# A change to a kernel

A Trainium2 kernel in raw Bass. Each change is traced through the code before it is run; then its result is given, and at the end why.

## The inputs

The reference program's inputs, by name, type and shape:

~~~text
dense_ctx: float32 [2048, 16]
ids: int32 [2048, 39]
tbl_0: float32 [1250, 16]
tbl_1: float32 [1250, 16]
tbl_2: float32 [1250, 16]
tbl_3: float32 [1250, 16]
tbl_4: float32 [1250, 16]
tbl_5: float32 [1000, 16]
tbl_6: float32 [1250, 16]
tbl_7: float32 [1000, 16]
tbl_8: float32 [125000, 16]
tbl_9: float32 [1250, 16]
tbl_10: float32 [1250, 16]
tbl_11: float32 [1250, 16]
tbl_12: float32 [125000, 16]
tbl_13: float32 [1250, 16]
tbl_14: float32 [125000, 16]
tbl_15: float32 [1250, 16]
tbl_16: float32 [1000, 16]
tbl_17: float32 [12500, 16]
tbl_18: float32 [125000, 16]
tbl_19: float32 [12500, 16]
tbl_20: float32 [125000, 16]
tbl_21: float32 [12500, 16]
tbl_22: float32 [125000, 16]
tbl_23: float32 [1000, 16]
tbl_24: float32 [1000, 16]
tbl_25: float32 [12500, 16]
tbl_26: float32 [1000, 16]
tbl_27: float32 [1250, 16]
tbl_28: float32 [125000, 16]
tbl_29: float32 [125000, 16]
tbl_30: float32 [125000, 16]
tbl_31: float32 [1250, 16]
tbl_32: float32 [1000, 16]
tbl_33: float32 [1250, 16]
tbl_34: float32 [12500, 16]
tbl_35: float32 [1250, 16]
tbl_36: float32 [125000, 16]
tbl_37: float32 [1000, 16]
tbl_38: float32 [1250, 16]
W_top1: float32 [208, 512]
b_top1: float32 [512]
W_top2: float32 [512, 256]
b_top2: float32 [256]
W_top3: float32 [256, 1]
L0_rec_W0: float32 [1521, 128]
L0_rec_W1: float32 [2496, 128]
~~~

## The kernel

This version passes the check below.

~~~python
from contextlib import ExitStack
import numpy as np
import concourse.bass as bass
from concourse import mybir
B, F, D = 2048, 39, 16
L, H = 128, 64
DENSE = 16
M1, M2 = 512, 256
MLP_COLS = 512
TILE = 128
TILES = B // TILE
DQ = 4
CHUNK = DQ * TILE
Q = D // DQ
GF = 10
FP = 4 * GF
R0 = 3
ROWS0 = R0 * F
PAIRS0 = [(b, v) for b in range(4) for v in range(2) if 6 * b + 3 * v < (F + 1) // 2]
A1, J1, T1, V1 = 8, 16, 5, 4
N0 = len(PAIRS0)
WAYS0 = ["ff", "ff", "fd", "d"]
WAYS1 = ["ppfd"] * T1
GROUPS = [("B", b, w) for b, w in enumerate(WAYS0)] + [("O", t, w) for t, w in enumerate(WAYS1)]
LAST_GROUPS = GROUPS[4:]
FIRST_O, LAST_B = 4, 3
NG = len(GROUPS)
AHEAD = 3
ZRING = 4
COPIES = [("xs", 0, 1, 4), ("a", 0, 3, 5), ("a", 1, 4, 6), ("v", 0, 6, 8), ("v", 1, 7, 9), ("v", 2, 8, 10), ("v", 3, 8, 10)]
LAST_COPIES = [(kind, v, min(before, NG - 2), min(step, NG - 1)) for kind, v, before, step in COPIES if kind == "v"]
NC = len(COPIES)
C_FIRST = 3 + NC
GATHERS = [{4: 1, 5: 2, 6: 1, 7: 2, 8: 4}, {4: 2, 5: 3, 6: 4}, {4: 1, 5: 2, 6: 1, 7: 2, 8: 4}, {4: 1, 5: 2, 6: 1, 7: 2, 8: 4}]
EARLY = sum(GATHERS[2].values()) + sum(GATHERS[3].values())
H_AFTER = 6
assert EARLY + sum(GATHERS[0].values()) + sum(GATHERS[1].values()) == F
assert [len(w) for w in WAYS0] == [sum(b == k for b, _ in PAIRS0) for k in range(4)] and all(len(w) == V1 for w in WAYS1)
assert NG * Q % ZRING == 0 and NG % AHEAD == 0 and NC * Q % 2 == 0
def part_row(p, f):
    return 32 * (f // GF) + GF * p + f % GF
def rows0(b, v):
    return min(R0, (F + 1) // 2 - 6 * b - 3 * v) * F
def rows1(t):
    return min(A1, -(-(F - t) // T1)) * J1
def rows_of(group):
    kind, b, ways = group
    return rows1(b) if kind == "O" else min(rows0(b, v) for v in range(len(ways)))
def has(group, way):
    return way is None or ("d" in group[2] and len(group[2]) > 1 if way == "both" else way in group[2])
def count_at(i, q, j, way=None, groups=GROUPS):
    n = lambda gs: sum(has(g, way) for g in gs)
    return i * (n(GROUPS) * Q) + (n(GROUPS[:4]) + n(GROUPS) * q + n(groups[:j]))
def copy_at(i, q, k):
    return i * (NC * Q) + (C_FIRST + NC * q + k)
def groups_of(q, last):
    return LAST_GROUPS if last and q == Q - 1 else GROUPS
def copies_of(q, last):
    return COPIES if not last or q < Q - 2 else LAST_COPIES if q == Q - 2 else []
def run_ahead(i, q, last):
    at = [(i, q, j, groups_of(q, last)) for j in range(AHEAD, len(groups_of(q, last)))]
    if q < Q - 1:
        return at + [(i, q + 1, j, groups_of(q + 1, last)) for j in range(AHEAD)]
    return at if last else at + [(i + 1, 0, j, GROUPS) for j in range(AHEAD)]
def build(nc, ids, tables, sel_x, sel_h, w0a, w0b, w1, dense_t, wt1a, wt1b, wt2, wt3, b1, b2, out):
    f32, f32r, bf16, i32 = mybir.dt.float32, mybir.dt.float32r, mybir.dt.bfloat16, mybir.dt.int32
    ALU, ACT = mybir.AluOpType, mybir.ActivationFunctionType
    ctx = ExitStack()
    with ctx:
        sb = lambda name, shape, dt: ctx.enter_context(nc.sbuf_tensor(name, shape, dt))
        sem = lambda name: ctx.enter_context(nc.semaphore(name))
        selx = sb("selx", [128, sel_x.shape[1]], bf16)
        selh0 = sb("selh0", [128, V1 * 128], f32)
        selh = sb("selh", [128, V1 * 128], f32r)
        w0 = sb("w0", [ROWS0, N0, L], f32)
        w0t = sb("w0t", [ROWS0, N0, L], f32)
        w1s = sb("w1s", [128, T1, V1, L], f32)
        w0h, w0l = sb("w0h", [ROWS0, N0, L], f32r), sb("w0l", [ROWS0, N0, L], f32r)
        w1h, w1l = sb("w1h", [128, T1, V1, L], f32r), sb("w1l", [128, T1, V1, L], f32r)
        wt1a_s = sb("wt1a_s", [H + DENSE, M1], f32)
        wt1b_s = sb("wt1b_s", [L, M1], f32)
        wt2_s = sb("wt2_s", [128, M1 // 128, M2], f32)
        wt3_s = sb("wt3_s", [128, M2 // 128], f32)
        b1_s = sb("b1_s", [128, M1 // 128], f32)
        b2_s = sb("b2_s", [128, M2 // 128], f32)
        ids_a = sb("ids_a", [128, EARLY], i32)
        ids_b = sb("ids_b", [128, F - EARLY], i32)
        emb = sb("emb", [128, FP, D], f32)
        rest = sb("rest", [128, FP, D], f32)
        parts = sb("parts", [128, D, 128], bf16)
        xs = sb("xs", [128, Q, CHUNK], bf16)
        aa = sb("aa", [ROWS0, 2, CHUNK], f32)
        hh = sb("hh", [128, CHUNK], f32r)
        vv = sb("vv", [128, 2, V1, CHUNK], f32)
        zz = sb("zz", [128, ZRING, V1 - 1, CHUNK], f32)
        zh = sb("zh", [128, ZRING, 3, CHUNK], f32r)
        zl = sb("zl", [128, ZRING, 3, CHUNK], f32r)
        sum0 = sb("sum0", [H, CHUNK], f32)
        sum1 = sb("sum1", [128, CHUNK], f32)
        half0 = sb("half0", [H, CHUNK // 2], f32)
        half1 = sb("half1", [128, CHUNK // 2], f32)
        feat0 = sb("feat0", [H + DENSE, B], f32)
        feat1 = sb("feat1", [L, B], f32)
        m1, m2 = zz[:, :, 0, :], zz[:, 0:M2 // 128, 1, :]
        ys = sb("ys", [1, B], f32)
        ps = lambda name: ctx.enter_context(nc.psum_tensor(name, [128, 512], f32))
        spread = [ps(f"spread{k}") for k in range(AHEAD)]
        copied = [ps(f"copied{k}") for k in range(2)]
        cur0, cur1, mlp = ps("cur0"), ps("cur1"), ps("mlp")
        mlp_banks = [*spread, copied[0], copied[1], cur1]
        consts_in, w1_in, mlp_in = sem("consts_in"), sem("w1_in"), sem("mlp_in")
        ida_in, idb_in = sem("ida_in"), sem("idb_in")
        gathers_begun = sem("gathers_begun")
        rows_a_in, rows_b_in = sem("rows_a_in"), sem("rows_b_in")
        zeroed = sem("zeroed")
        weights_ready = sem("weights_ready")
        w0_high, w0_split, w1_high, w1_split = sem("w0_high"), sem("w0_split"), sem("w1_high"), sem("w1_split")
        high_split = sem("high_split")
        low_split = sem("low_split")
        copies_made, copies_taken = sem("copies_made"), sem("copies_taken")
        spreads_made, products_made = sem("spreads_made"), sem("products_made")
        bank_read = sem("bank_read")
        high_p, high_d = sem("high_p"), sem("high_d")
        low_p, low_d = sem("low_p"), sem("low_d")
        groups_done = sem("groups_done")
        h_high, h_ready = sem("h_high"), sem("h_ready")
        sums_made = sem("sums_made")
        folds_made = sem("folds_made")
        m1_done, m1_relu, m2_done, m2_relu = sem("m1_done"), sem("m1_relu"), sem("m2_done"), sem("m2_relu")
        y_done, y_taken = sem("y_done"), sem("y_taken")
        out_sent = sem("out_sent")
        CONSTS, MLPS = 4, 7
        SELA = 0
        SELB = SELA + 2 * ROWS0
        SELO = SELB + 4 * ROWS0
        SELI = SELO + T1 * 128
        as_bf16 = lambda bank: bank[:, :].bitcast(bf16)
        by_field = lambda x: x[:, :, :].rearrange("s (g r) d -> s g r d", g=4)
        ring = lambda i, q, j: count_at(0, q, j) % ZRING
        bank_of = lambda i, q, j: count_at(0, q, j) % AHEAD
        def part(p):
            return parts[:, :, :].rearrange("s d (g r) -> s g r d", g=4)[:, :, GF * p:GF * p + GF, :]
        with nc.Block() as block:
            @block.sync
            def _(sp):
                sp.dma_start(ids_a[:, :], ids[0:TILE, 0:EARLY]).then_inc(ida_in, 16)
                sp.dma_start(ids_b[:, :], ids[0:TILE, EARLY:F]).then_inc(idb_in, 16)
                sp.dma_start(w0[:, :, :], w0a).then_inc(consts_in, 16)
                sp.dma_start(w0t[:, :, :], w0b).then_inc(consts_in, 16)
                sp.dma_start(selx[:, :], sel_x).then_inc(consts_in, 16)
                sp.dma_start(selh0[:, :], sel_h).then_inc(consts_in, 16)
                sp.dma_start(w1s[:, :, :, :], w1).then_inc(w1_in, 16)
                sp.dma_start(feat0[H:H + DENSE, :], dense_t).then_inc(mlp_in, 16)
                sp.dma_start(wt1a_s[:, :], wt1a).then_inc(mlp_in, 16)
                sp.dma_start(wt1b_s[:, :], wt1b).then_inc(mlp_in, 16)
                sp.dma_start(wt2_s[:, :, :], wt2).then_inc(mlp_in, 16)
                sp.dma_start(wt3_s[:, :], wt3).then_inc(mlp_in, 16)
                sp.dma_start(b1_s[:, :], b1).then_inc(mlp_in, 16)
                sp.dma_start(b2_s[:, :], b2).then_inc(mlp_in, 16)
                sp.wait_ge(rows_a_in, 16 * EARLY)
                sp.dma_start(ids_a[:, :], ids[TILE:2 * TILE, 0:EARLY]).then_inc(ida_in, 16)
                sp.wait_ge(rows_b_in, 16 * (F - EARLY))
                sp.dma_start(ids_b[:, :], ids[TILE:2 * TILE, EARLY:F]).then_inc(idb_in, 16)
                with sp.Fori(0, TILES - 1) as i:
                    sp.wait_ge(rows_a_in, i * (16 * EARLY) + 2 * 16 * EARLY)
                    sp.dma_start(ids_a[:, :], ids[bass.ds(i * TILE + 2 * TILE, TILE), 0:EARLY]).then_inc(ida_in, 16)
                    sp.wait_ge(rows_b_in, i * (16 * (F - EARLY)) + 2 * 16 * (F - EARLY))
                    sp.dma_start(ids_b[:, :], ids[bass.ds(i * TILE + 2 * TILE, TILE), EARLY:F]).then_inc(idb_in, 16)
                sp.wait_ge(idb_in, 16 * (TILES + 1))
                sp.wait_ge(y_taken, B // MLP_COLS + 1)
                sp.dma_start(out, ys[:, :]).then_inc(out_sent, 16)
                sp.wait_ge(out_sent, 16)
            @block.gpsimd
            def _(pool):
                def gather(t, first, end):
                    for f in range(first, end):
                        if f in (0, EARLY):
                            pool.wait_ge(idb_in if f else ida_in, t * 16 + 16)
                            pool.sem_inc(gathers_begun, 1)
                        at = ids_b[:, f - EARLY:f - EARLY + 1] if f >= EARLY else ids_a[:, f:f + 1]
                        nc.gpsimd.indirect_dma_start(emb[:, f, :], None, tables[f],
                                                     bass.IndirectOffsetOnAxis(ap=at, axis=0)).then_inc(rows_b_in if f >= EARLY else rows_a_in, 16)
                def split_rests(t):
                    pool.wait_ge(high_split, t * 2 + 1)
                    nc.gpsimd.tensor_tensor(by_field(rest), by_field(emb), part(0), ALU.subtract).then_inc(low_split, 1)
                    pool.wait_ge(high_split, t * 2 + 2)
                    nc.gpsimd.tensor_tensor(part(2), by_field(rest), part(1), ALU.subtract).then_inc(low_split, 1)
                def fold(t, sums, half, feat, rows, ready, done):
                    pool.wait_ge(sums_made, ready)
                    nc.gpsimd.tensor_tensor(half[0:rows, :], sums[0:rows, 0:CHUNK // 2], sums[0:rows, CHUNK // 2:CHUNK],
                                            ALU.add).then_inc(folds_made, 1)
                    pool.wait_ge(folds_made, done - 1)
                    nc.gpsimd.tensor_tensor(feat[0:rows, bass.ds(t * TILE, TILE)], half[0:rows, 0:TILE],
                                            half[0:rows, TILE:2 * TILE], ALU.add).then_inc(folds_made, 1)
                def fold0(t):
                    fold(t, sum0, half0, feat0, H, t * 8 + 7, t * 4 + 3)
                def fold1(t):
                    fold(t, sum1, half1, feat1, L, t * 8 + 10, t * 4 + 5)
                def rests(i, q, j, groups):
                    group = groups[j]
                    n, rows, z = group[2].count("p"), rows_of(group), ring(i, q, j)
                    if n:
                        pool.wait_ge(high_p, count_at(i, q, j, "p", groups) + 1)
                        nc.gpsimd.tensor_tensor(zl[0:rows, z, 0:n, :], zz[0:rows, z, 0:n, :],
                                                zh[0:rows, z, 0:n, :].bitcast(f32), ALU.subtract).then_inc(low_p, 1)
                def slot(i, q, last=False):
                    f = (EARLY if q < 2 else 0) + (sum(GATHERS[q - 1].values()) if q % 2 else 0)
                    for n, at in enumerate(run_ahead(i, q, last)):
                        rests(*at)
                        if q == 3 and n == 0:
                            fold0(i)
                        more = GATHERS[q].get(n + AHEAD, 0)
                        if more and not last:
                            gather(i + (1 if q < 2 else 2), f, f + more)
                            f += more
                    if q == 1 and not last:
                        split_rests(i + 1)
                    if q == 3:
                        fold1(i)
                nc.gpsimd.memset(emb[:, F:FP, :], 0.0).then_inc(folds_made, 1)
                nc.gpsimd.memset(parts[:, :, :], 0.0).then_inc(zeroed, 1)
                gather(0, 0, F)
                split_rests(0)
                gather(1, 0, EARLY)
                for j in range(AHEAD):
                    rests(0, 0, j, GROUPS)
                with pool.Fori(0, TILES - 1) as i:
                    for q in range(Q):
                        slot(i, q)
                for q in range(Q):
                    slot(TILES - 1, q, last=True)
            @block.scalar
            def _(act):
                def split_parts(t):
                    act.wait_ge(rows_a_in, t * (16 * EARLY) + 16 * EARLY)
                    act.wait_ge(rows_b_in, t * (16 * (F - EARLY)) + 16 * (F - EARLY))
                    nc.scalar.activation(part(0), by_field(emb), ACT.Copy).then_inc(high_split, 1)
                    act.wait_ge(low_split, t * 2 + 1)
                    nc.scalar.activation(part(1), by_field(rest), ACT.Copy).then_inc(high_split, 1)
                def take(kind, k, c, bank, chunk):
                    act.wait_ge(copies_made, c + 1)
                    if kind == "xs":
                        to, of = xs[:, chunk % Q, :], as_bf16(copied[bank])[:, 0:CHUNK]
                    elif kind == "a":
                        to, of = aa[:, k, :], copied[bank][0:ROWS0, :]
                    else:
                        to, of = vv[:, chunk % 2, k, :], copied[bank][:, :]
                    nc.scalar.activation(to, of, ACT.Copy).then_inc(copies_taken, 1)
                def h_rounded(n_done):
                    act.wait_ge(groups_done, n_done)
                    nc.scalar.activation(hh[H:L, :], cur0[H:L, :], ACT.Relu).then_inc(h_high, 1)
                def rounded(group, u, z, bank):
                    n, rows = group[2].count("p"), rows_of(group)
                    if n or "d" in group[2]:
                        act.wait_ge(products_made, u + 1)
                    if n:
                        nc.scalar.activation(zh[0:rows, z, 0:n, :], zz[0:rows, z, 0:n, :], ACT.Copy).then_inc(high_p, 1)
                    if "d" in group[2]:
                        nc.scalar.activation(zh[0:rows, z, 2, :], spread[bank][0:rows, :], ACT.Copy).then_inc(high_d, 1)
                def slot_rounded(i, q, j, groups):
                    rounded(groups[j], count_at(i, q, j), ring(i, q, j), bank_of(i, q, j))
                def slot(i, q, last=False):
                    for n, at in enumerate(run_ahead(i, q, last)):
                        slot_rounded(*at)
                        for k, (kind, v, _, step) in enumerate(copies_of(q, last)):
                            if step != n + AHEAD:
                                continue
                            if kind == "a" and v == 0:
                                act.wait_ge(products_made, count_at(i, q, LAST_B) + 1)
                            if kind == "v" and v == 0:
                                act.wait_ge(products_made, count_at(i, q, 0))
                            take(kind, v, copy_at(i, q, k), copy_at(0, q, k) % 2, q + (1 if kind == "v" else 2))
                        if n + AHEAD == H_AFTER and groups_of(q, last) is GROUPS:
                            act.wait_ge(copies_made, copy_at(i, q, 0))
                            h_rounded(count_at(i, q, LAST_B) + 1)
                    if q == 1 and not last:
                        act.wait_ge(copies_made, copy_at(i, 1, 0) + 1)
                        split_parts(i + 1)
                act.wait_ge(weights_ready, 1)
                nc.scalar.activation(w0h[:, :, :], w0[:, :, :], ACT.Copy).then_inc(w0_high, 1)
                act.wait_ge(w1_in, 16)
                nc.scalar.activation(w1h[:, :, :, :], w1s[:, :, :, :], ACT.Copy).then_inc(w1_high, 1)
                act.wait_ge(zeroed, 1)
                split_parts(0)
                take("xs", 0, 0, 0, 0)
                take("a", 0, 1, 1, 0)
                take("a", 1, 2, 0, 0)
                take("xs", 0, 3, 1, 1)
                for b in range(4):
                    rounded(GROUPS[b], b, b % ZRING, b % AHEAD)
                h_rounded(4)
                act.wait_ge(products_made, 4)
                for k, (kind, v, _, _) in list(enumerate(COPIES))[1:]:
                    take(kind, v, 3 + k, (3 + k) % 2, 0)
                for j in range(AHEAD):
                    slot_rounded(0, 0, j, GROUPS)
                with act.Fori(0, TILES - 1) as i:
                    for q in range(Q):
                        slot(i, q)
                for q in range(Q):
                    slot(TILES - 1, q, last=True)
                act.wait_ge(mlp_in, 16 * MLPS)
                act.sem_inc(y_taken, 1)
                with act.Fori(0, B // MLP_COLS) as c:
                    for m in range(M1 // 128):
                        act.wait_ge(m1_done, c * (M1 // 128) + (m + 1))
                        nc.scalar.activation(m1[:, m, :], mlp_banks[m][:, :], ACT.Relu, bias=b1_s[:, m:m + 1]).then_inc(m1_relu, 1)
                    for m in range(M2 // 128):
                        act.wait_ge(m2_done, c * (M2 // 128) + (m + 1))
                        nc.scalar.activation(m2[:, m, :], mlp_banks[4 + m][:, :], ACT.Relu, bias=b2_s[:, m:m + 1]).then_inc(m2_relu, 1)
                    act.wait_ge(y_done, c + 1)
                    nc.scalar.activation(ys[0:1, bass.ds(c * MLP_COLS, MLP_COLS)], mlp[0:1, :], ACT.Copy).then_inc(y_taken, 1)
            @block.vector
            def _(dve):
                def product(group, u, z, bank, taken, chunk, reads):
                    kind, b, ways = group
                    rows = rows_of(group)
                    dve.wait_ge(spreads_made, u + 1)
                    dve.wait_ge(copies_taken, taken)
                    other = aa[0:rows, :, :] if kind == "B" else vv[0:rows, chunk % 2, :, :]
                    n = len(ways) - ways.count("d")
                    if n:
                        one = spread[bank][0:rows, :].unsqueeze(1).to_broadcast([rows, n, CHUNK])
                        last = nc.vector.tensor_tensor(zz[0:rows, z, 0:n, :], one, other[:, 0:n, :], ALU.mult)
                    if "d" in ways:
                        if n:
                            last.then_inc(bank_read, 1)
                            dve.wait_ge(bank_read, reads)
                        last = nc.vector.tensor_tensor(spread[bank][0:rows, :], spread[bank][0:rows, :], other[:, n, :], ALU.mult)
                    last.then_inc(products_made, 1)
                def rest_of(group, number, z, bank):
                    rows = rows_of(group)
                    if "d" in group[2]:
                        dve.wait_ge(high_d, number + 1)
                        nc.vector.tensor_tensor(zl[0:rows, z, 2, :], spread[bank][0:rows, :], zh[0:rows, z, 2, :].bitcast(f32),
                                                ALU.subtract).then_inc(low_d, 1)
                def h_rest(number):
                    dve.wait_ge(h_high, number)
                    nc.vector.scalar_tensor_tensor(out=hh[0:H, :], in0=cur0[H:L, :], scalar=0.0, in1=hh[H:L, :].bitcast(f32),
                                                   op0=ALU.max, op1=ALU.subtract).then_inc(h_ready, 1)
                def add_up(sums, cur, rows, first, free, inc):
                    if first:
                        if free is not None:
                            dve.wait_ge(folds_made, free)
                        nc.vector.tensor_scalar(sums[0:rows, :], cur[0:rows, :], 0.0, None, ALU.max).then_inc(sums_made, inc)
                    else:
                        nc.vector.scalar_tensor_tensor(out=sums[0:rows, :], in0=cur[0:rows, :], scalar=0.0, in1=sums[0:rows, :],
                                                       op0=ALU.max, op1=ALU.add).then_inc(sums_made, inc)
                def slot_product(i, q, j, groups):
                    dve.wait_ge(groups_done, count_at(i, q, j) - (ZRING - 1))
                    if groups is LAST_GROUPS:
                        taken = copy_at(i, Q - 2, len(LAST_COPIES))
                    else:
                        taken = copy_at(i, q - 1, 3) if groups[j][0] == "B" else copy_at(i, q - 1, NC)
                    product(groups[j], count_at(i, q, j), ring(i, q, j), bank_of(i, q, j), taken, q,
                            count_at(i, q, j, "both", groups) + 1)
                def slot_rest(i, q, j, groups):
                    rest_of(groups[j], count_at(i, q, j, "d", groups), ring(i, q, j), bank_of(i, q, j))
                def slot(i, q, last=False):
                    groups = groups_of(q, last)
                    before = (i, q, AHEAD - 1, groups)
                    for n, at in enumerate(run_ahead(i, q, last)):
                        slot_product(*at)
                        slot_rest(*before)
                        before = at
                        if n + AHEAD == H_AFTER and groups is GROUPS:
                            h_rest(i * Q + (q + 2))
                            add_up(sum0, cur0, H, q == Q - 1, i * 4 + 3, 1)
                    if groups is LAST_GROUPS:
                        slot_rest(*before)
                    dve.wait_ge(groups_done, count_at(i, q, len(groups) - 1) + 1)
                    add_up(sum1, cur1, L, q == 0, i * 4 + 1, 2 if groups is LAST_GROUPS else 1)
                dve.wait_ge(consts_in, 16 * CONSTS)
                nc.vector.tensor_tensor(w0[:, :, :], w0[:, :, :], w0t[:, :, :], ALU.add).then_inc(weights_ready, 1)
                nc.vector.tensor_copy(selh[:, :], selh0[:, :]).then_inc(weights_ready, 1)
                dve.wait_ge(w0_high, 1)
                nc.vector.tensor_tensor(w0l[:, :, :], w0[:, :, :], w0h[:, :, :].bitcast(f32), ALU.subtract).then_inc(w0_split, 1)
                dve.wait_ge(w1_high, 1)
                nc.vector.tensor_tensor(w1l[:, :, :, :], w1s[:, :, :, :], w1h[:, :, :, :].bitcast(f32), ALU.subtract).then_inc(w1_split, 1)
                number = lambda b, way: sum(has(g, way) for g in GROUPS[:b])
                for b in range(4):
                    if b == 3:
                        dve.wait_ge(groups_done, 1)
                    product(GROUPS[b], b, b % ZRING, b % AHEAD, 3, 0, number(b, "both") + 1)
                    rest_of(GROUPS[b], number(b, "d"), b % ZRING, b % AHEAD)
                h_rest(1)
                add_up(sum0, cur0, H, True, None, 2)
                for j in range(AHEAD):
                    slot_product(0, 0, j, GROUPS)
                    if j:
                        slot_rest(0, 0, j - 1, GROUPS)
                with dve.Fori(0, TILES - 1) as i:
                    for q in range(Q):
                        slot(i, q)
                for q in range(Q):
                    slot(TILES - 1, q, last=True)
            @block.tensor
            def _(pe):
                def make_copy(kind, k, bank, chunk):
                    x = xs[:, chunk % Q, :]
                    if kind == "xs":
                        for d in range(DQ):
                            last = nc.tensor.transpose(as_bf16(copied[bank])[:, d * TILE:(d + 1) * TILE],
                                                       parts[:, (chunk % Q) * DQ + d, :], selx[:, SELI:SELI + 128])
                    elif kind == "a":
                        last = nc.tensor.matmul(copied[bank][0:ROWS0, :], selx[:, SELA + k * ROWS0:SELA + (k + 1) * ROWS0], x,
                                                start=True, stop=True)
                    else:
                        last = nc.tensor.matmul(copied[bank][:, :], selh[:, k * 128:(k + 1) * 128], hh[:, :], start=True, stop=True)
                    last.then_inc(copies_made, 1)
                def make_spread(group, bank, chunk):
                    kind, b, _ = group
                    at, rows = (SELB + b * ROWS0, ROWS0) if kind == "B" else (SELO + b * 128, 128)
                    nc.tensor.matmul(spread[bank][0:rows, :], selx[:, at:at + rows], xs[:, chunk % Q, :],
                                     start=True, stop=True).then_inc(spreads_made, 1)
                def contract(group, u, z, nd, np_):
                    kind, b, ways = group
                    rows = rows_of(group)
                    acc = cur0 if kind == "B" else cur1
                    first = group in (GROUPS[0], GROUPS[FIRST_O])
                    final = group in (GROUPS[LAST_B], GROUPS[-1])
                    terms = []
                    for v in sorted(range(len(ways)), key=lambda v: ("fdp".index(ways[v]), v)):
                        if kind == "B":
                            p = PAIRS0.index((b, v))
                            w, wh, wl = w0[:, p, :], w0h[:, p, :], w0l[:, p, :]
                        else:
                            w, wh, wl = w1s[:, b, v, :], w1h[:, b, v, :], w1l[:, b, v, :]
                        if ways[v] == "f":
                            terms.append((w, zz[:, z, v, :], (products_made, u + 1)))
                        else:
                            k, ready = (2, (low_d, nd + 1)) if ways[v] == "d" else (v, (low_p, np_ + 1))
                            terms += [(wh, zh[:, z, k, :], ready), (wl, zh[:, z, k, :], None), (wh, zl[:, z, k, :], None)]
                    for n, (w, x, ready) in enumerate(terms):
                        if ready:
                            pe.wait_ge(*ready)
                        last = nc.tensor.matmul(acc[:, :], w[0:rows, :], x[0:rows, :], start=first and n == 0,
                                                stop=final and n == len(terms) - 1)
                    last.then_inc(groups_done, 1)
                def slot_copy(i, q, k, kind, v):
                    c = copy_at(i, q, k)
                    pe.wait_ge(copies_taken, c - 1)
                    if kind == "xs" and q == 2:
                        pe.wait_ge(low_split, i * 2 + 4)
                    if kind == "a" and v == 0:
                        pe.wait_ge(copies_taken, copy_at(i, q, 0) + 1)
                    if kind == "v" and v == 0:
                        pe.wait_ge(h_ready, i * Q + (q + 2))
                    make_copy(kind, v, copy_at(0, q, k) % 2, q + 2)
                def slot_spread(i, q, j, groups, used):
                    if has(used[3][used[2]], "d"):
                        pe.wait_ge(low_d, count_at(used[0], used[1], used[2], "d", used[3]) + 1)
                    else:
                        pe.wait_ge(products_made, count_at(*used[:3]) + 1)
                    make_spread(groups[j], bank_of(i, q, j), q + 1 if groups[j][0] == "B" else q)
                def slot(i, q, last=False):
                    groups = groups_of(q, last)
                    spreads = dict(enumerate(run_ahead(i, q, last)))
                    for j, group in enumerate(groups):
                        if j in spreads:
                            slot_spread(*spreads[j], (i, q, j, groups))
                        for k, (kind, v, before, _) in enumerate(copies_of(q, last)):
                            if before == j:
                                slot_copy(i, q, k, kind, v)
                        if group == GROUPS[0]:
                            pe.wait_ge(sums_made, i * 8 + (2 * q + 1))
                        if group == GROUPS[FIRST_O]:
                            pe.wait_ge(sums_made, i * 8 + (2 * q + 2))
                        contract(group, count_at(i, q, j), ring(i, q, j),
                                 count_at(i, q, j, "d", groups), count_at(i, q, j, "p", groups))
                pe.wait_ge(weights_ready, 2)
                pe.wait_ge(low_split, 2)
                make_copy("xs", 0, 0, 0)
                pe.wait_ge(copies_taken, 1)
                make_copy("a", 0, 1, 0)
                make_copy("a", 1, 0, 0)
                for b in range(3):
                    make_spread(GROUPS[b], b % AHEAD, 0)
                pe.wait_ge(copies_taken, 2)
                make_copy("xs", 0, 1, 1)
                pe.wait_ge(w0_split, 1)
                number = lambda b, way: sum(has(g, way) for g in GROUPS[:b])
                for b in range(4):
                    if b == 1:
                        make_spread(GROUPS[3], 3 % AHEAD, 0)
                    contract(GROUPS[b], b, b % ZRING, number(b, "d"), number(b, "p"))
                for k, (kind, v, _, _) in list(enumerate(COPIES))[1:]:
                    pe.wait_ge(copies_taken, max(C_FIRST - NC + k - 1, 4))
                    if kind == "v":
                        pe.wait_ge(h_ready, 1)
                    make_copy(kind, v, (C_FIRST - NC + k) % 2, 1)
                pe.wait_ge(products_made, 4)
                pe.wait_ge(low_d, number(4, "d"))
                for j in range(AHEAD):
                    make_spread(GROUPS[j], bank_of(0, 0, j), 1)
                pe.wait_ge(w1_split, 1)
                with pe.Fori(0, TILES - 1) as i:
                    for q in range(Q):
                        slot(i, q)
                for q in range(Q):
                    slot(TILES - 1, q, last=True)
                pe.wait_ge(mlp_in, 16 * MLPS)
                pe.wait_ge(folds_made, 4 * TILES + 1)
                with pe.Fori(0, B // MLP_COLS) as c:
                    cols = bass.ds(c * MLP_COLS, MLP_COLS)
                    for m in range(M1 // 128):
                        nc.tensor.matmul(mlp_banks[m][:, :], wt1a_s[:, m * 128:(m + 1) * 128], feat0[:, cols], start=True, stop=False)
                        nc.tensor.matmul(mlp_banks[m][:, :], wt1b_s[:, m * 128:(m + 1) * 128], feat1[:, cols],
                                         start=False, stop=True).then_inc(m1_done, 1)
                    for k in range(M1 // 128):
                        pe.wait_ge(m1_relu, c * (M1 // 128) + (k + 1))
                        for m in range(M2 // 128):
                            last = nc.tensor.matmul(mlp_banks[4 + m][:, :], wt2_s[:, k, m * 128:(m + 1) * 128], m1[:, k, :],
                                                    start=k == 0, stop=k == M1 // 128 - 1)
                            if k == M1 // 128 - 1:
                                last.then_inc(m2_done, 1)
                    pe.wait_ge(y_taken, c + 1)
                    for k in range(M2 // 128):
                        pe.wait_ge(m2_relu, c * (M2 // 128) + (k + 1))
                        last = nc.tensor.matmul(mlp[0:1, :], wt3_s[:, k:k + 1], m2[:, k, :], start=k == 0, stop=k == M2 // 128 - 1)
                    last.then_inc(y_done, 1)
def _indices():
    w0a = np.full((ROWS0, N0), -1)
    w0b = np.full((ROWS0, N0), -1)
    for p, (b, v) in enumerate(PAIRS0):
        for m in range(rows0(b, v)):
            r, i = divmod(m, F)
            x, y = (i - 3 * v) % F, (i + 6 * b + r) % F
            w0a[m, p] = x * F + y
            if x != y:
                w0b[m, p] = y * F + x
    w1 = np.full((128, T1 * V1), -1)
    for t in range(T1):
        for v in range(V1):
            for m in range(rows1(t)):
                a, j = divmod(m, J1)
                w1[m, t * V1 + v] = (T1 * a + t) * H + J1 * v + j
    return w0a, w0b, w1
def _selections():
    x = np.zeros((128, 2 * ROWS0 + 4 * ROWS0 + T1 * 128 + 128), np.float32)
    at = 0
    for v in range(2):
        for m in range(ROWS0):
            for p in range(3):
                x[part_row(p, (m % F - 3 * v) % F), at + m] = 1
        at += ROWS0
    for b in range(4):
        for m in range(ROWS0):
            for p in range(3):
                x[part_row(p, (m % F + 6 * b + m // F) % F), at + m] = 1
        at += ROWS0
    for t in range(T1):
        for m in range(rows1(t)):
            for p in range(3):
                x[part_row(p, T1 * (m // J1) + t), at + m] = 1
        at += 128
    x[:, at:] = np.eye(128)
    h = np.zeros((128, V1 * 128), np.float32)
    for v in range(V1):
        for m in range(128):
            h[J1 * v + m % J1, v * 128 + m] = h[H + J1 * v + m % J1, v * 128 + m] = 1
    return x, h
def kernel(**inputs):
    import ml_dtypes
    import concourse.bacc as _bacc
    from concourse.bass_utils import run_bass_kernel_spmd as _run
    get = lambda n: np.asarray(inputs[n])
    def rows(w, at):
        out = w[np.maximum(at, 0)]
        out[at < 0] = 0
        return np.ascontiguousarray(out)
    w0a, w0b, w1 = _indices()
    sel_x, sel_h = _selections()
    wt1 = get("W_top1")
    wl0 = np.concatenate([get("L0_rec_W0")[:, H:], get("L0_rec_W0")[:, :H]], axis=1)
    arrays = {
        "ids": np.concatenate([get("ids"), np.zeros((TILE, F), get("ids").dtype)], axis=0),
        **{f"tbl_{f}": get(f"tbl_{f}") for f in range(F)},
        "sel_x": sel_x.astype(ml_dtypes.bfloat16), "sel_h": sel_h,
        "w0a": rows(wl0, w0a), "w0b": rows(wl0, w0b), "w1": rows(get("L0_rec_W1"), w1).reshape(128, T1, V1, L),
        "dense_t": np.ascontiguousarray(get("dense_ctx").T),
        "wt1a": np.concatenate([wt1[:L - H], wt1[L - H + L:]], axis=0), "wt1b": wt1[L - H:L - H + L],
        "wt2": get("W_top2").reshape(M1 // 128, 128, M2).transpose(1, 0, 2),
        "wt3": get("W_top3").reshape(M2 // 128, 128).T,
        "b1": get("b_top1").reshape(M1 // 128, 128).T, "b2": get("b_top2").reshape(M2 // 128, 128).T,
    }
    arrays = {n: np.ascontiguousarray(a) for n, a in arrays.items()}
    nc = _bacc.Bacc("TRN2", target_bir_lowering=False, num_devices=1)
    d = {n: nc.dram_tensor(f"in_{n}", a.shape, mybir.dt.from_np(a.dtype), kind="ExternalInput").ap() for n, a in arrays.items()}
    out = nc.dram_tensor("out_y", (B, 1), mybir.dt.float32, kind="ExternalOutput").ap()
    build(nc, d["ids"], [d[f"tbl_{f}"] for f in range(F)], d["sel_x"], d["sel_h"], d["w0a"], d["w0b"], d["w1"], d["dense_t"],
          d["wt1a"], d["wt1b"], d["wt2"], d["wt3"], d["b1"], d["b2"], out.rearrange("b one -> one b"))
    r = _run(nc, [{f"in_{n}": a for n, a in arrays.items()}], core_ids=[0])
    return r.results[0]["out_y"]
~~~

## The check

Each version is built for the chip and then run in the instruction-level simulator with its race detector on. The run must end, and the outputs must be finite and agree with the reference within bounds. A version can fail by a data race, a semaphore race, a deadlock, NaN or inf, wrong values, a read of memory that it has not written, or a refusal by the build. The simulator fills memory that was never written with NaN and refuses most reads of bytes that still belong to an earlier tile.

## Change 1, to the kernel above

~~~diff
--- before.py
+++ after.py
@@ -34,6 +34,7 @@
 GATHERS = [{4: 1, 5: 2, 6: 1, 7: 2, 8: 4}, {4: 2, 5: 3, 6: 4}, {4: 1, 5: 2, 6: 1, 7: 2, 8: 4}, {4: 1, 5: 2, 6: 1, 7: 2, 8: 4}]
 EARLY = sum(GATHERS[2].values()) + sum(GATHERS[3].values())
 H_AFTER = 6
+SUM1_AFTER = 4
 assert EARLY + sum(GATHERS[0].values()) + sum(GATHERS[1].values()) == F
 assert [len(w) for w in WAYS0] == [sum(b == k for b, _ in PAIRS0) for k in range(4)] and all(len(w) == V1 for w in WAYS1)
 assert NG * Q % ZRING == 0 and NG % AHEAD == 0 and NC * Q % 2 == 0
@@ -124,7 +125,8 @@
         low_p, low_d = sem("low_p"), sem("low_d")
         groups_done = sem("groups_done")
         h_high, h_ready = sem("h_high"), sem("h_ready")
-        sums_made = sem("sums_made")
+        sums0_made = sem("sums0_made")
+        sums1_made = sem("sums1_made")
         folds_made = sem("folds_made")
         m1_done, m1_relu, m2_done, m2_relu = sem("m1_done"), sem("m1_relu"), sem("m2_done"), sem("m2_relu")
         y_done, y_taken = sem("y_done"), sem("y_taken")
@@ -167,6 +169,7 @@
                     sp.wait_ge(rows_b_in, i * (16 * (F - EARLY)) + 2 * 16 * (F - EARLY))
                     sp.dma_start(ids_b[:, :], ids[bass.ds(i * TILE + 2 * TILE, TILE), EARLY:F]).then_inc(idb_in, 16)
                 sp.wait_ge(idb_in, 16 * (TILES + 1))
+                sp.wait_ge(rows_b_in, 16 * (TILES * (F - EARLY) + sum(GATHERS[0].values())))
                 sp.wait_ge(y_taken, B // MLP_COLS + 1)
                 sp.dma_start(out, ys[:, :]).then_inc(out_sent, 16)
                 sp.wait_ge(out_sent, 16)
@@ -185,17 +188,17 @@
                     nc.gpsimd.tensor_tensor(by_field(rest), by_field(emb), part(0), ALU.subtract).then_inc(low_split, 1)
                     pool.wait_ge(high_split, t * 2 + 2)
                     nc.gpsimd.tensor_tensor(part(2), by_field(rest), part(1), ALU.subtract).then_inc(low_split, 1)
-                def fold(t, sums, half, feat, rows, ready, done):
-                    pool.wait_ge(sums_made, ready)
+                def fold(t, sums, half, feat, rows, made, ready, done):
+                    pool.wait_ge(made, ready)
                     nc.gpsimd.tensor_tensor(half[0:rows, :], sums[0:rows, 0:CHUNK // 2], sums[0:rows, CHUNK // 2:CHUNK],
                                             ALU.add).then_inc(folds_made, 1)
                     pool.wait_ge(folds_made, done - 1)
                     nc.gpsimd.tensor_tensor(feat[0:rows, bass.ds(t * TILE, TILE)], half[0:rows, 0:TILE],
                                             half[0:rows, TILE:2 * TILE], ALU.add).then_inc(folds_made, 1)
                 def fold0(t):
-                    fold(t, sum0, half0, feat0, H, t * 8 + 7, t * 4 + 3)
+                    fold(t, sum0, half0, feat0, H, sums0_made, t * 4 + 4, t * 4 + 3)
                 def fold1(t):
-                    fold(t, sum1, half1, feat1, L, t * 8 + 10, t * 4 + 5)
+                    fold(t, sum1, half1, feat1, L, sums1_made, t * 4 + 5, t * 4 + 5)
                 def rests(i, q, j, groups):
                     group = groups[j]
                     n, rows, z = group[2].count("p"), rows_of(group), ring(i, q, j)
@@ -203,20 +206,20 @@
                         pool.wait_ge(high_p, count_at(i, q, j, "p", groups) + 1)
                         nc.gpsimd.tensor_tensor(zl[0:rows, z, 0:n, :], zz[0:rows, z, 0:n, :],
                                                 zh[0:rows, z, 0:n, :].bitcast(f32), ALU.subtract).then_inc(low_p, 1)
-                def slot(i, q, last=False):
+                def slot(i, q, first=False, last=False):
                     f = (EARLY if q < 2 else 0) + (sum(GATHERS[q - 1].values()) if q % 2 else 0)
                     for n, at in enumerate(run_ahead(i, q, last)):
                         rests(*at)
-                        if q == 3 and n == 0:
+                        if q == Q - 1 and n == 0:
                             fold0(i)
+                        if q == 0 and n + AHEAD == SUM1_AFTER + 1 and not first:
+                            fold1(i - 1)
                         more = GATHERS[q].get(n + AHEAD, 0)
                         if more and not last:
                             gather(i + (1 if q < 2 else 2), f, f + more)
                             f += more
                     if q == 1 and not last:
                         split_rests(i + 1)
-                    if q == 3:
-                        fold1(i)
                 nc.gpsimd.memset(emb[:, F:FP, :], 0.0).then_inc(folds_made, 1)
                 nc.gpsimd.memset(parts[:, :, :], 0.0).then_inc(zeroed, 1)
                 gather(0, 0, F)
@@ -224,11 +227,14 @@
                 gather(1, 0, EARLY)
                 for j in range(AHEAD):
                     rests(0, 0, j, GROUPS)
+                slot(0, 0, first=True)
                 with pool.Fori(0, TILES - 1) as i:
-                    for q in range(Q):
+                    for q in range(1, Q):
                         slot(i, q)
-                for q in range(Q):
+                    slot(i + 1, 0)
+                for q in range(1, Q):
                     slot(TILES - 1, q, last=True)
+                fold1(TILES - 1)
             @block.scalar
             def _(act):
                 def split_parts(t):
@@ -261,6 +267,9 @@
                     rounded(groups[j], count_at(i, q, j), ring(i, q, j), bank_of(i, q, j))
                 def slot(i, q, last=False):
                     for n, at in enumerate(run_ahead(i, q, last)):
+                        if n + AHEAD == H_AFTER and groups_of(q, last) is GROUPS:
+                            act.wait_ge(copies_made, copy_at(i, q, 0))
+                            h_rounded(count_at(i, q, LAST_B) + 1)
                         slot_rounded(*at)
                         for k, (kind, v, _, step) in enumerate(copies_of(q, last)):
                             if step != n + AHEAD:
@@ -270,9 +279,6 @@
                             if kind == "v" and v == 0:
                                 act.wait_ge(products_made, count_at(i, q, 0))
                             take(kind, v, copy_at(i, q, k), copy_at(0, q, k) % 2, q + (1 if kind == "v" else 2))
-                        if n + AHEAD == H_AFTER and groups_of(q, last) is GROUPS:
-                            act.wait_ge(copies_made, copy_at(i, q, 0))
-                            h_rounded(count_at(i, q, LAST_B) + 1)
                     if q == 1 and not last:
                         act.wait_ge(copies_made, copy_at(i, 1, 0) + 1)
                         split_parts(i + 1)
@@ -294,10 +300,12 @@
                     take(kind, v, 3 + k, (3 + k) % 2, 0)
                 for j in range(AHEAD):
                     slot_rounded(0, 0, j, GROUPS)
+                slot(0, 0)
                 with act.Fori(0, TILES - 1) as i:
-                    for q in range(Q):
+                    for q in range(1, Q):
                         slot(i, q)
-                for q in range(Q):
+                    slot(i + 1, 0)
+                for q in range(1, Q):
                     slot(TILES - 1, q, last=True)
                 act.wait_ge(mlp_in, 16 * MLPS)
                 act.sem_inc(y_taken, 1)
@@ -338,14 +346,14 @@
                     dve.wait_ge(h_high, number)
                     nc.vector.scalar_tensor_tensor(out=hh[0:H, :], in0=cur0[H:L, :], scalar=0.0, in1=hh[H:L, :].bitcast(f32),
                                                    op0=ALU.max, op1=ALU.subtract).then_inc(h_ready, 1)
-                def add_up(sums, cur, rows, first, free, inc):
+                def add_up(sums, cur, rows, first, free, made):
                     if first:
                         if free is not None:
                             dve.wait_ge(folds_made, free)
-                        nc.vector.tensor_scalar(sums[0:rows, :], cur[0:rows, :], 0.0, None, ALU.max).then_inc(sums_made, inc)
+                        nc.vector.tensor_scalar(sums[0:rows, :], cur[0:rows, :], 0.0, None, ALU.max).then_inc(made, 1)
                     else:
                         nc.vector.scalar_tensor_tensor(out=sums[0:rows, :], in0=cur[0:rows, :], scalar=0.0, in1=sums[0:rows, :],
-                                                       op0=ALU.max, op1=ALU.add).then_inc(sums_made, inc)
+                                                       op0=ALU.max, op1=ALU.add).then_inc(made, 1)
                 def slot_product(i, q, j, groups):
                     dve.wait_ge(groups_done, count_at(i, q, j) - (ZRING - 1))
                     if groups is LAST_GROUPS:
@@ -356,7 +364,7 @@
                             count_at(i, q, j, "both", groups) + 1)
                 def slot_rest(i, q, j, groups):
                     rest_of(groups[j], count_at(i, q, j, "d", groups), ring(i, q, j), bank_of(i, q, j))
-                def slot(i, q, last=False):
+                def slot(i, q, first=False, last=False):
                     groups = groups_of(q, last)
                     before = (i, q, AHEAD - 1, groups)
                     for n, at in enumerate(run_ahead(i, q, last)):
@@ -365,11 +373,17 @@
                         before = at
                         if n + AHEAD == H_AFTER and groups is GROUPS:
                             h_rest(i * Q + (q + 2))
-                            add_up(sum0, cur0, H, q == Q - 1, i * 4 + 3, 1)
+                        if n + AHEAD == H_AFTER + 1 and groups is GROUPS:
+                            add_up(sum0, cur0, H, q == Q - 1, i * 4 + 3, sums0_made)
+                        if n + AHEAD == (SUM1_AFTER if groups is GROUPS else AHEAD) and not first:
+                            finish(i if q else i - 1, (q - 1) % Q, GROUPS)
                     if groups is LAST_GROUPS:
                         slot_rest(*before)
+                    if groups is LAST_GROUPS:
+                        finish(i, q, groups)
+                def finish(i, q, groups):
                     dve.wait_ge(groups_done, count_at(i, q, len(groups) - 1) + 1)
-                    add_up(sum1, cur1, L, q == 0, i * 4 + 1, 2 if groups is LAST_GROUPS else 1)
+                    add_up(sum1, cur1, L, q == 0, i * 4 + 1, sums1_made)
                 dve.wait_ge(consts_in, 16 * CONSTS)
                 nc.vector.tensor_tensor(w0[:, :, :], w0[:, :, :], w0t[:, :, :], ALU.add).then_inc(weights_ready, 1)
                 nc.vector.tensor_copy(selh[:, :], selh0[:, :]).then_inc(weights_ready, 1)
@@ -384,15 +398,18 @@
                     product(GROUPS[b], b, b % ZRING, b % AHEAD, 3, 0, number(b, "both") + 1)
                     rest_of(GROUPS[b], number(b, "d"), b % ZRING, b % AHEAD)
                 h_rest(1)
-                add_up(sum0, cur0, H, True, None, 2)
+                add_up(sum0, cur0, H, True, None, sums0_made)
+                dve.sem_inc(sums1_made, 1)
                 for j in range(AHEAD):
                     slot_product(0, 0, j, GROUPS)
                     if j:
                         slot_rest(0, 0, j - 1, GROUPS)
+                slot(0, 0, first=True)
                 with dve.Fori(0, TILES - 1) as i:
-                    for q in range(Q):
+                    for q in range(1, Q):
                         slot(i, q)
-                for q in range(Q):
+                    slot(i + 1, 0)
+                for q in range(1, Q):
                     slot(TILES - 1, q, last=True)
             @block.tensor
             def _(pe):
@@ -463,9 +480,9 @@
                             if before == j:
                                 slot_copy(i, q, k, kind, v)
                         if group == GROUPS[0]:
-                            pe.wait_ge(sums_made, i * 8 + (2 * q + 1))
+                            pe.wait_ge(sums0_made, i * 4 + (q + 1))
                         if group == GROUPS[FIRST_O]:
-                            pe.wait_ge(sums_made, i * 8 + (2 * q + 2))
+                            pe.wait_ge(sums1_made, i * 4 + (q + 1))
                         contract(group, count_at(i, q, j), ring(i, q, j),
                                  count_at(i, q, j, "d", groups), count_at(i, q, j, "p", groups))
                 pe.wait_ge(weights_ready, 2)
@@ -494,10 +511,12 @@
                 for j in range(AHEAD):
                     make_spread(GROUPS[j], bank_of(0, 0, j), 1)
                 pe.wait_ge(w1_split, 1)
+                slot(0, 0)
                 with pe.Fori(0, TILES - 1) as i:
-                    for q in range(Q):
+                    for q in range(1, Q):
                         slot(i, q)
-                for q in range(Q):
+                    slot(i + 1, 0)
+                for q in range(1, Q):
                     slot(TILES - 1, q, last=True)
                 pe.wait_ge(mlp_in, 16 * MLPS)
                 pe.wait_ge(folds_made, 4 * TILES + 1)
~~~

### Trace

1. Hunks in order.
 - `SUM1_AFTER = 4` is new.
 - `sums_made` becomes `sums0_made` and `sums1_made`.
 - SP gains a final wait on `rows_b_in`.
 - Pool: `fold` takes the semaphore. `fold1(i - 1)` moves into slot q=0 at n=2. Slot (0,0) is peeled in front of the loop, the loop runs q=1..3 and then `slot(i + 1, 0)`, and `fold1(TILES - 1)` closes.
 - ACT: `h_rounded` moves ahead of `slot_rounded` at n=3, with the same peeling.
 - DVE: the sum0 add moves to n=4. The sum1 add becomes `finish` at n=1 of the next slot. `dve.sem_inc(sums1_made, 1)` is added, with the same peeling.
 - PE: the two sum waits are split, with the same peeling.

2. Constants. NG=9, Q=4, AHEAD=3, ZRING=4, NC=7. EARLY=20, so F-EARLY=19, and `GATHERS[0]` sums to 10. `run_ahead` gives n=0..8, which is groups 3..8 and then the next slot's 0..2. In slot (15,3) it gives only groups 3 and 4.

3. Peeling. The trips are (0,0), then for i=0 (0,1),(0,2),(0,3),(1,0), up to i=14 ending in (15,0), then (15,1..3). Each slot occurs once. Does (15,0) without `last=True` differ? `groups_of` and `copies_of` return the same lists for q=0, and so does `run_ahead`. Only Pool's `more and not last` changes: `gather(16, 20, 30)` now runs.

4. Is that gather legal? It waits `idb_in` >= 16*16+16 = 272, which is 17 loads. SP makes 2+15 = 17, the last from rows 2048..2175, and `ids` is padded by TILE rows. SP issues that load only after `rows_b_in` >= 16*304 = 4864, so tile 15's rows have landed and no tile-16 increment can help meet an earlier wait. The `emb` fields 20..29 were last read by ACT and Pool in the split of tile 15 in slot (14,1), and Pool waits `high_split` and then runs many rests before this gather. Nothing reads them later.

5. SP's new wait: 16*(16*19+10) = 5024. Increments on `rows_b_in`: tiles 0..15 give 304 gathers and tile 16 gives 10, so 314*16 = 5024. It is reached exactly, and Pool's path to it does not need anything SP does afterwards.

6. `sums0_made`. The prologue gives 1, and slot (i,q) raises it to 4i+q+2. PE before B0 of (i,q) waits 4i+q+1, the previous slot's add. Middle trip (5,2): it waits 23, and slot (5,1) gave 23. `fold0(t)` waits 4t+4, which slot (t,2) gives; for t=15 it is 64, from (15,2). The reset in slot (i,3) waits `folds_made` 4i+3, which `fold0(i)` reaches.

7. `sums1_made`. `sem_inc` gives 1, and `finish` of slot (i,q) gives 4i+q+2. PE before the first O group waits 4i+q+1: (0,0) waits 1; (15,3) waits 64, from `finish(15,2)`. Could the early `sem_inc` stand for a real sum? Value 1 guards only the first use of `cur1`, which nobody has read. The first real increment needs groups done after that wait. `fold1(t)` waits 4t+5, equal to `finish(t,3)`; for t=15 that is 65.

8. `folds_made`. Start 1 (memset). `fold0(t)` gives 4t+2 and 4t+3, `fold1(t)` gives 4t+4 and 4t+5. Program order on Pool is still fold0(t), fold1(t), fold0(t+1). The sum1 reset in `finish(i,0)` waits 4i+1: 1 for i=0, and for i=1 it is 5, from `fold1(0)` in slot (1,0). PE's final wait of 65 is met by the closing `fold1(15)`.

9. Can `finish` deadlock? In a full slot it follows product 4 and rest 3. Product 4 waits `groups_done` for group 0 of this slot and spread 4, which PE issues before contract 1. Contract 0 waits only on the sum0 add, made at n=4 of the previous slot. Rest 3 needs `high_d` from ACT's n=0. `finish` needs the previous slot's contract 8, whose rest DVE made there at n=6. PE blocks at contract 4, and DVE needs no contract 4 before it. In slot (15,3), the first O group is index 0: product 3 waits for groups before index 0 only, and rest 2 needs ACT's earlier work. `finish(15,2)` at n=0 then precedes product 4, which needs contract 0. The `else AHEAD` arm breaks that cycle.

10. Pool's `fold1(i-1)` at n=2 follows `rests` of group 5, so needs product 5, which DVE issues after `finish` at n=1. Product 5 needs contract 1 and spread 5, neither of which needs the fold. The fold's consumer is `finish(i,0)`, a slot later. No cycle.

11. `h_rounded` earlier on ACT. It waits contract 3, which needs `low_d` of B3 (DVE n=1, ACT n=0) and copy a0; a0 waits xs taken, done at step 4, n=1. Copy a1 comes after contract 3 on PE. ACT therefore holds nothing contract 3 needs. The `copy_at(i,q,0)` wait still covers the last v copy that read `hh`. DVE's `h_rest` at n=3 needs `h_high`, while rest 5 before it uses `high_d` from ACT n=2. Rest 6 at n=4 uses ACT's rounding after `h_rounded`; also free of a cycle.

12. PSUM `cur0`: ACT reads, then `h_high`, then DVE `h_rest`, then the sum0 read; PE writes after `sums0_made`. Rows 64..127 are never read by both engines at once. `cur1`: DVE reads after `groups_done`, PE writes after `sums1_made`, and the MLP's reuse comes after `folds_made` 65.

13. Same-engine read-after-write on `sum0` and `sum1`, which the Trainium skill's VectorE page warns the DRAIN does not protect. PE waited for the earlier add before the contracts whose `groups_done` the next add waits on (for `sum0`, through `h_high`). The chain is closed for both.

14. Did removing the slot-end `groups_done` wait expose ring slots? Product u waits `groups_done` >= u-3, covering `zz`. ACT's `zh` follows `products_made`, Pool's `zl` follows `high_p`, and DVE's `zl` follows its own product. Spread banks are guarded by `low_d` or `products_made` on PE. `vv` and `aa` overwrites wait on `products_made`. All of these stand alone.

15. Build matters: operands, shapes and engines are unchanged. One semaphore is added. `(i+1)-1` is register arithmetic like the other index expressions. `finish` is defined before the first `slot` call.

16. No fault was found. The riskiest new access is the deferred DVE read of `cur1` against PE's first O contract, and `pe.wait_ge(sums1_made, i * 4 + (q + 1))` closes it. The tile-16 gather is closed by the `idb_in` wait and SP's exact final wait. The forecast is a pass.

Verdict before the run: it passes the check (chance of passing: 90 in 100).

### Result

The version passed the check.

## Why change 1 passed

A near version deadlocked:

~~~text
DeadlockException: Deadlock detected!
simulate(): machine quiescent with 10 timeline(s) still parked — deadlock:
  Core 0: DVE waits for PE, PE waits for DVE.
  The program has branches, so an instruction said to be still to come may never run.
  Core 0: DVE is stuck at I-1913 (EventSemaphore, just before kernel.py:332): groups_done (Sem125) is 571 and must be >= 572. PE I-3107 (Matmult, kernel.py:454) would add 1, but comes 10 instructions after I-3094, where PE is stuck; 4 more instructions would add to it.
[cut]
~~~

From that version to this one:

~~~diff
--- before.py
+++ after.py
@@ -376,5 +376,5 @@
                         if n + AHEAD == H_AFTER + 1 and groups is GROUPS:
                             add_up(sum0, cur0, H, q == Q - 1, i * 4 + 3, sums0_made)
-                        if n + AHEAD == SUM1_AFTER and not first:
+                        if n + AHEAD == (SUM1_AFTER if groups is GROUPS else AHEAD) and not first:
                             finish(i if q else i - 1, (q - 1) % Q, GROUPS)
                     if groups is LAST_GROUPS:
~~~

The change moves the `sum1` add of a slot into the next slot, behind a product. That is tightest in slot (15,3), which has only the five O groups, so its contract 0 is already the first to overwrite `cur1`. There PE waits `sums1_made, i * 4 + (q + 1)`, which is 64, and only `finish` for (15,2) brings it to 64.

Product 4 of that slot waits `count_at(i, q, j) - (ZRING - 1)`. Its number is 571 + 4 = 575, so it needs 572, meaning contract 0 must be done.

In the near version `n + AHEAD == SUM1_AFTER` puts `finish` at n=1, behind product 4. DVE then needs contract 0 while PE needs `finish`. The message shows this: `groups_done` is 571 and must be at least 572, PE I-3107 would add 1, and PE is stuck at I-3094, likely the `sums1_made` wait.

The passing line `(SUM1_AFTER if groups is GROUPS else AHEAD)` puts `finish` at n=0, behind product 3, which needs only 571. In full slots contracts 0 to 3 go to `cur0`, so n=1 is safe there. The deciding rule comes from the code: the increment that a wait needs must be reachable without first passing that wait. The message confirms it.

The trace in hindsight. The forecast was right. Step 9 decided it: it found that product 4 needs contract 0 in slot (15,3) and that the `else AHEAD` arm breaks the cycle, which the near run confirms. One phrase there is false: "Contract 0 waits only on the sum0 add". `contract` also waits `products_made` at `u + 1`; product 0 was issued in the previous slot, so the conclusion stands. The counts 272, 4864, 5024, 23, 64 and 65 recount correctly. The pass settles the deadlock and race doubts of steps 4 to 14 in the simulator, and the build doubt of step 15; the chip was not run.

To carry over. When an accumulator's read is deferred behind later products, check the shortened last slot separately: if its first group already overwrites that accumulator, the read must come before any product whose ring wait needs that group done.
